# A change to a kernel

A Trainium2 kernel in raw Bass. Each change is traced through the code before it is run; then its result is given, and at the end why.

## The inputs

From the reference program:

~~~python
kernel_name = 'mk_decoder_preln_d2_seqx_r2_93de48'
~~~

The reference program's inputs, by name, type and shape:

~~~text
x: float32 [2, 2048, 512]
ctx_1024: float32 [2, 77, 512]
mask_BxSxS2_ff1: float32 [2, 2048, 77]
L0_attn_Wq: float32 [512, 512]
L0_attn_bq: float32 [512]
L0_attn_Wk: float32 [512, 512]
L0_attn_bk: float32 [512]
L0_attn_Wv: float32 [512, 512]
L0_attn_bv: float32 [512]
L0_xattn_Wq: float32 [512, 512]
L0_xattn_bq: float32 [512]
L0_xattn_Wk: float32 [512, 512]
L0_xattn_bk: float32 [512]
L0_xattn_Wv: float32 [512, 512]
L0_xattn_bv: float32 [512]
L0_ffn_qweights: int32 [6, 512, 512]
L0_ffn_scales: float32 [6, 512, 32]
L0_ffn_biases: float32 [6, 512]
L0_ffn_lora_a: float32 [6, 32, 512]
L0_ffn_lora_b: float32 [6, 512, 32]
L0_ffn_ln_gamma: float32 [3, 512]
L0_ffn_ln_beta: float32 [3, 512]
L1_attn_Wq: float32 [512, 512]
L1_attn_bq: float32 [512]
L1_attn_Wk: float32 [512, 512]
L1_attn_bk: float32 [512]
L1_attn_Wv: float32 [512, 512]
L1_attn_bv: float32 [512]
L1_attn_k_kernel: float32 [512, 1024]
L1_attn_k_D: float32 [512]
L1_attn_ssm_kernel: float32 [512, 1024]
L1_attn_D: float32 [512]
L1_attn_Wo: float32 [512, 512]
L1_attn_bo: float32 [512]
L1_xattn_Wq: float32 [512, 512]
L1_xattn_Wk: float32 [512, 512]
L1_xattn_Wv: float32 [512, 512]
L1_xattn_Wo: float32 [512, 512]
L1_ffn_gate_kernel: float32 [512, 64]
L1_ffn_w0: float32 [64, 512, 1024]
L1_ffn_w1: float32 [64, 512, 1024]
L1_ffn_wo: float32 [64, 1024, 512]
~~~

## The kernel

This version passes the check below. Parts that the changes do not touch are left out, as marked.

~~~python
import numpy as np
import concourse.bass as bass
from concourse import mybir
from contextlib import ExitStack
F32 = mybir.dt.float32
I32 = mybir.dt.int32
U32 = mybir.dt.uint32
ALU = mybir.AluOpType
ACT = mybir.ActivationFunctionType
AX = mybir.AxisListType
P = 128
B, S, D = 2, 2048, 512
N = B * S
KD = D // P
TJ = 4
CH = TJ * P
NC = N // CH
# ... lines 18 to 83 left out
class Front:
# ... lines 85 to 136 left out
    def normalise(self, dve, c, p, extra=()):
        for j in range(TJ):
            self.normalise_tile(dve, c, p, j, extra)
# ... lines 140 to 147 left out
    def turn(self, pe, c, p, ident, nb=2):
        for j in range(TJ):
            self.turn_tile(pe, c, p, j, ident, nb)
    def turn_tile(self, pe, c, p, j, ident, nb=2):
        if self.norm:
            pe.wait_ge(*self.xn_done(c, j + 1))
        elif j == 0:
# ... lines 155 to 160 left out
    def keep(self, act, c, p, used, nb=2):
        act.wait_ge(*used)
        for j in range(TJ):
            self.keep_tile(act, c, p, j, nb)
# ... lines 165 to 169 left out
def stage_attention(nc, x_in, x_out, ident_d, tri_d, wqT, wkT, wv, bq, bk, bv):
    NJ = S // P
    with Stage(nc, "at") as st:
# ... lines 173 to 245 left out
        after = lambda b, g, it: b * NW + WIDE.index((g, it)) + 1
# ... lines 247 to 267 left out
        def _(sp):
            def load_x(b, ci):
                c = b * CB + ci
                if b and ci < 2:
                    sp.wait_ge(wide_mm, after(b - 1, 0, NJ - 1))
                    st.plain(sp)
                elif ci >= 2:
                    sp.wait_ge(base_done, c - 1)
                    st.plain(sp)
                sp.dma_start(x[:, ci % 2], chunk_rows(x_in, c)).then_inc(x_in_s[ci % 2], 16)
# ... lines 278 to 283 left out
            load_x(0, 0)
# ... lines 285 to 287 left out
            load_x(0, 1)
# ... lines 289 to 291 left out
            for b in range(B):
                load_x(b, 2)
                load_x(b, 3)
                store(b, 0)
                if b + 1 < B:
                    load_x(b + 1, 0)
                    load_x(b + 1, 1)
# ... lines 299 to 320 left out
        def _(dve):
# ... lines 322 to 332 left out
            def normalise(c):
                p = c % 2
                dve.wait_ge(rs_done, c + 1)
                if c >= 2:
                    dve.wait_ge(x_mm, part(c - 2, TJ - 1))
                    dve.wait_ge(base_done, c - 1)
                    dve.wait_ge(prod_done, part(c - 2, TJ - 1))
                if c and c % CB == 0:
                    dve.wait_ge(wide_mm, after(c // CB - 1, 1, NJ - 1))
                for j in range(TJ):
                    dve.tensor_scalar(xn[:, p, j, :], x[:, p, j, :], mv[:, p, j, 0:1], rs[:, p, j:j + 1],
                                      ALU.subtract, ALU.mult).then_inc(xn_done, 1)
# ... lines 345 to 371 left out
            normalise(0)
            stats(1)
            normalise(1)
# ... lines 375 to 383 left out
            for b in range(B):
                for ci in (2, 3):
                    stats(b * CB + ci)
                    normalise(b * CB + ci)
                    shift(b * CB + ci)
                for j in range(NJ):
# ... lines 390 to 410 left out
                    if b + 1 < B and j >= 12:
# ... lines 412 to 414 left out
                        else:
                            normalise(c)
# ... lines 417 to 420 left out
        def _(act):
            def keep(c):
                for j in range(TJ):
                    act.wait_ge(x_mm, part(c, j))
                    t = (c % CB) * TJ + j
                    act.activation(xT[:, :, t * P:(t + 1) * P], ps[:, j % 2, :].rearrange("p (k t) -> p k t", k=KD), ACT.Copy).then_inc(xT_done, 1)
# ... lines 427 to 437 left out
            keep(0)
            act.wait_ge(u_set, 2)
            for b in range(B):
                for ci in range(1, CB):
                    keep(b * CB + ci)
# ... lines 443 to 456 left out
                if b + 1 < B:
                    keep((b + 1) * CB)
        @block.tensor
        def _(pe):
            def turn(c):
                for j in range(TJ):
                    pe.wait_ge(xn_done, part(c, j))
                    if part(c, j) > 2:
                        pe.wait_ge(xT_done, part(c, j) - 2)
                    for k in range(KD):
                        i = pe.transpose(ps[:, j % 2, k * P:(k + 1) * P], xn[:, c % 2, j, k * P:(k + 1) * P], ident[:, :])
                    i.then_inc(x_mm, 1)
# ... lines 469 to 510 left out
            turn(0)
            pe.wait_ge(m_set, KD)
            pe.wait_ge(u_set, 3)
            for b in range(B):
                for ci in range(1, CB):
                    turn(b * CB + ci)
# ... lines 517 to 536 left out
                if b + 1 < B:
                    turn((b + 1) * CB)
# ... lines 539 to 587 left out
def stage_cross(nc, st, ahead, nxt, x_in, x_out, mask_d, biased=False, wo=None, xn_out=None):
# ... lines 589 to 599 left out
    with st:
# ... lines 601 to 672 left out
        for g in range(-U, G + LO + 1):
            for c in range(NC):
                for t in range(TJ):
                    if turn_step(c, t) == g:
                        side.append(("turn", c * TJ + t))
# ... lines 678 to 682 left out
        def freed(events, n):
            kind, i = events[n]
            return {"turn": xT_done, "q": q_done, "out": y_done}[kind], i + 1
# ... lines 686 to 688 left out
        def _(sp):
            def load_x(c):
                sp.dma_start(x[:, c % XR], chunk_rows(x_in, c)).then_inc(x_ld[c % XR], 16)
# ... lines 692 to 696 left out
            load_x(1)
# ... lines 698 to 701 left out
            load_x(2)
            load_x(3)
# ... lines 704 to 706 left out
            for c in range(NC):
# ... lines 708 to 725 left out
                if c + XR < NC:
                    load_x(c + XR)
# ... lines 728 to 780 left out
        def _(dve):
# ... lines 782 to 792 left out
            def normalise(c, t):
                p = c % 2
                dve.wait_ge(rs_done, c + 1)
                if c >= 2:
                    dve.wait_ge(x_mm, part(c - 2, t))
                dve.tensor_scalar(xn[:, p, t, :], x[:, c % XR, t, :], mv[:, p, t, 0:1], rs[:, p, t:t + 1],
                                  ALU.subtract, ALU.mult).then_inc(xn_done, 1)
# ... lines 800 to 803 left out
            def score(g):
# ... lines 805 to 811 left out
                if masked(g):
                    if not gated:
                        dve.wait_ge(mask_set, c + 1)
                    elif g == 0:
# ... lines 816 to 864 left out
            for t in range(TJ):
                normalise(0, t)
# ... lines 867 to 875 left out
            for g in range(G + LO + 2):
# ... lines 877 to 881 left out
                if g < G:
                    score(g)
                    if u < TJ and c + 1 < NC:
                        normalise(c + 1, u)
# ... lines 886 to 897 left out
        def _(act):
            def keep(c, t):
                act.wait_ge(x_mm, part(c, t))
                if t == 0 and c >= 2:
                    act.wait_ge(q_mm, part(c - 2, KD - 1))
                act.activation(xT[:, c % 2, :, t * P:(t + 1) * P], ps[:, 5, :].rearrange("p (k t) -> p k t", k=KD), ACT.Copy).then_inc(xT_done, 1)
# ... lines 904 to 930 left out
            for t in range(TJ):
                keep(0, t)
            for m in range(KD):
                keep_q(0, m)
            for g in range(G + LV):
# ... lines 936 to 942 left out
                for c in range(1, NC):
                    for t in range(TJ):
                        if turn_step(c, t) == g:
                            keep(c, t)
# ... lines 947 to 961 left out
        def _(pe):
            def turn(c, t):
                n = side_at["turn", c * TJ + t]
                pe.wait_ge(xn_done, part(c, t))
                if n:
                    pe.wait_ge(*freed(side, n - 1))
                for k in range(KD):
                    i = pe.transpose(ps[:, 5, k * P:(k + 1) * P], xn[:, c % 2, t, k * P:(k + 1) * P], ident[:, :])
                i.then_inc(x_mm, 1)
# ... lines 971 to 1038 left out
            for t in range(TJ):
                turn(0, t)
# ... lines 1041 to 1046 left out
            for g in range(G + LO + 1):
# ... lines 1048 to 1051 left out
                for c in range(1, NC):
                    for t in range(TJ):
                        if turn_step(c, t) == g:
                            turn(c, t)
# ... lines 1056 to 1094 left out
def stage_ffn(nc, st, nxt, x_in, x_out, bias, gamma, beta):
    NB = 3
    NS = NB * NC
# ... lines 1098 to 1101 left out
    with st:
# ... lines 1103 to 1126 left out
        rows_in = st.sem("rows_in")
        b1_in = st.sem("b1_in")
        lora_mm = st.sem("lora_mm")
        scaled = st.sem("scaled")
        w_done = st.sem("w_done")
        w_t_done = st.sem("w_t_done")
        w_s_done = st.sem("w_s_done")
        g_t_done = st.sem("g_t_done")
        h_s_done = st.sem("h_s_done")
        bn_done = st.sem("bn_done")
        mv_done = st.sem("mv_done")
        var_done = st.sem("var_done")
        rs_done = st.sem("rs_done")
        xn_done = st.sem("xn_done")
        x_mm = st.sem("x_mm")
        hT_set = st.sem("hT_set")
        bn2_done = st.sem("bn2_done")
        mv2_done = st.sem("mv2_done")
        var2_done = st.sem("var2_done")
        rs2_done = st.sem("rs2_done")
        z_done = st.sem("z_done")
        g_mm = st.sem("g_mm")
        g_done = st.sem("g_done")
        p1_mm, p2_mm, p3_mm, p4_mm, p5_mm, p6_mm, p7_mm = (st.sem(f"p{i}_mm") for i in range(1, 8))
        c11_set, c12_set, c22_set = st.sem("c11_set"), st.sem("c12_set"), st.sem("c22_set")
        c11_done, c12_done, c21_done, c22_done = (st.sem(f"c{i}_done") for i in (11, 12, 21, 22))
        o_mm = st.sem("o_mm")
        o_done = st.sem("o_done")
        base_done = st.sem("base_done")
        stored = [st.sem("stored0"), st.sem("stored1")]
        block = st.ctx.enter_context(nc.Block())
        FIRST, SECOND, WHOLE = range(3)
        X2, X3, X4 = range(3)
        S1, S2, S4, S3 = range(4)
        TILES = (0, 2, 1, 3)
        LAST = (NB - 1) * NC
        units = [(FIRST, 0, tb) for tb in range(2)]
        for s in range(NS):
            if s + 1 < NS:
                units += [(FIRST, s + 1, tb) for tb in range(2)]
            units += [(SECOND if s < LAST else WHOLE, s, tb) for tb in range(2)]
        unit_at = {u: g for g, u in enumerate(units)}
        fast_before = [sum(k != WHOLE for k, _, _ in units[:g]) for g in range(len(units) + 1)]
        nth = lambda kind, s, tb: fast_before[unit_at[kind, s, tb]] + 1
        part = lambda s, u: s * TJ + u + 1
        seq = lambda s, j: s * TJ + TILES.index(j) + 1
        whole_part = lambda s, u: (s - LAST) * TJ + u + 1
        QUARTERS = [(b, i, k) for b in range(NB) for i in range(2) for k in range(KD)]
# ... lines 1175 to 1181 stand in the diff
            return tickets.setdefault(key, len(tickets))
        for s in range(-1, NS):
            for j in TILES:
                ticket(("x", 0, TILES.index(j)) if s < 0 else ("g", s, j))
            for tb in range(2):
                for n in at_step[s][2 * tb:2 * tb + 2] if s < 0 else ():
                    ticket(("l", n))
                for j in (2 * tb, 2 * tb + 1) if s + 2 < NC else ():
                    ticket(("x", s + 2, j))
            for n in at_step.get(s, ()) if s >= 0 else ():
                ticket(("l", n))
        ticket_key = {t: k for k, t in tickets.items()}
        side_bank = lambda key: 6 + tickets[key] % 2
        def side_free(key):
            t = tickets[key] - 2
            if t < 0:
                return []
            k = ticket_key[t]
            return [{"x": lambda c, j: (hT_set, part(c, j)), "g": lambda s, j: (g_done, seq(s, j)), "l": lambda n: (w_done, n + 1)}[k[0]](*k[1:])]
        def rows(s, u=None):
            c = s % NC
            return slice(c * CH, (c + 1) * CH) if u is None else slice(c * CH + u * P, c * CH + (u + 1) * P)
        lora_bank = lambda n: n if n < KD else side_bank(("l", n))
        lo, hi = slice(0, HW), slice(HW, D)
        def chunk_set(s):
            n = nth(SECOND, s, 1)
            return [(c11_done, n), (c12_done, n), (c22_done, n), (c21_done, n)]
        @block.sync
        def _(sp):
            def load_x(c):
                if c >= 2:
                    sp.wait_ge(xn_done, part(c - 2, TJ - 1))
                    st.plain(sp)
                sp.dma_start(x[:, c % 2], chunk_rows(x_in, c)).then_inc(x_in_s[c % 2], 16)
            def load_w(b, i):
                n = 2 * b + i
                if n:
                    sp.wait_ge(scaled, KD * n)
                    st.plain(sp)
                if n > 1 and i == 0:
                    sp.wait_ge(lora_mm, KD * n)
# ... lines 1223 to 1233 stand in the diff
            load_x(2)
            load_x(3)
            load_w(1, 0)
            for c in range(4, NC):
                load_x(c)
            load_w(1, 1)
            load_w(2, 0)
            sp.wait_ge(c21_done, nth(FIRST, NC - 1, 1))
            st.plain(sp)
            sp.dma_start(b0[:, 0], row(bias[2 * NB - 1])).then_inc(b1_in, 16)
            load_w(2, 1)
            sp.wait_ge(xn_done, part(NC - 1, TJ - 1))
            st.plain(sp)
            for c in range(2):
                sp.dma_start(x[:, c], chunk_rows(x_in, c)).then_inc(x_in_s[c], 16)
            for c in range(NC):
                s = LAST + c
                if c < NC - 1:
                    sp.wait_ge(o_done, whole_part(s, TJ - 1))
                    st.plain(sp)
                    sp.dma_start(chunk_rows(x_out, c), xn[:, c % 2]).then_inc(stored[c % 2], 16)
                else:
                    for u in range(TJ):
                        sp.wait_ge(o_done, whole_part(s, u))
                        st.plain(sp)
                        sp.dma_start(chunk_rows(x_out, c)[:, u, :], xn[:, c % 2, u, :]).then_inc(nxt.tail, 16)
                if c == NC - 3:
                    sp.wait_ge(stored[0], 16)
                    st.plain(sp)
                    nxt.early(sp)
                if c + 2 < NC:
                    sp.wait_ge(base_done, c + 1)
                    st.plain(sp)
                    sp.dma_start(x[:, c % 2], chunk_rows(x_in, c + 2)).then_inc(x_in_s[c % 2], 16)
            sp.wait_ge(stored[0], 16 * (NC // 2))
            sp.wait_ge(stored[1], 16 * (NC // 2 - 1))
        @block.gpsimd
        def _(pool):
            pool.memset(half[:, :], -0.5).then_inc(half_set, 1)
            pool.wait_ge(half_set, 1)
            def rstd(c):
                p = c % 2
                pool.wait_ge(mv_done, part(c, TJ - 1))
                if c >= 2:
                    pool.wait_ge(xn_done, part(c - 2, TJ - 1))
                pool.tensor_scalar(rs[:, p], mv[:, p, :, 1], EPS, None, ALU.add).then_inc(var_done, 1)
                pool.tensor_scalar(nm[:, p], mv[:, p, :, 0], -1.0, None, ALU.mult).then_inc(var_done, 1)
                pool.wait_ge(var_done, 2 * c + 2)
# ... lines 1282 to 1340 left out
            for s in range(-1, NS):
                if 0 <= s < LAST:
                    mix_hidden(s)
                if s + 1 < NS:
                    rstd2(s + 1, 0)
                if s >= 0 and s + 1 < NS:
                    rstd2(s + 1, 1)
                if s + 2 < NS:
# ... lines 1349 to 1358 left out
        def _(dve):
            def row_stats(c, j):
                p = c % 2
                if j == 0:
                    dve.wait_ge(x_in_s[p], 16 * (c // 2 + 1))
                dve.bn_stats(bn[:, p, j, :], x[:, p, j, :]).then_inc(bn_done, 1)
            def row_moments(c):
                p = c % 2
                if c >= 2:
                    dve.wait_ge(rs_done, 2 * c - 2)
                    dve.wait_ge(xn_done, part(c - 2, TJ - 1))
                for j in range(TJ):
                    dve.wait_ge(bn_done, part(c, j))
                    dve.bn_aggr(mv[:, p, j, :], bn[:, p, j, :]).then_inc(mv_done, 1)
            def dequantise(n):
                b, i, k = QUARTERS[n]
                if k == 0:
                    dve.wait_ge(q_in, 16 * (1 + KD) * (2 * b + i + 1))
                dst = w[:, b % 2, i, k, :]
                if b == 2 and k == 0:
                    dve.wait_ge(p4_mm, nth(FIRST if i == 0 else SECOND, NC - 1, 1))
                dve.scalar_tensor_tensor(dst, qi[:, k, :], 7.5, sc[:, k, :], ALU.subtract, ALU.mult).then_inc(scaled, 1)
                dve.wait_ge(scaled, n + 1)
                dve.wait_ge(lora_mm, n + 1)
                dve.scalar_tensor_tensor(dst, dst, 1.0 / 7.5, ps[:, lora_bank(n), :], ALU.mult, ALU.add).then_inc(w_done, 1)
            def mix_first(b):
                v = w[:, b % 2, 0]
                b11, b12, b21, b22 = v[:, 0:HK, lo], v[:, 0:HK, hi], v[:, HK:KD, lo], v[:, HK:KD, hi]
                dve.wait_ge(w_done, KD * (2 * b + 1))
                if b:
                    dve.wait_ge(p4_mm, nth(FIRST, b * NC - 1, 1))
                dve.tensor_tensor(w_t[:, X3], b22, b12, ALU.subtract).then_inc(w_t_done, 1)
                dve.wait_ge(w_t_done, 4 * b + 1)
                dve.tensor_tensor(b12, b12, b11, ALU.subtract).then_inc(w_t_done, 1)
                dve.wait_ge(w_t_done, 4 * b + 2)
                dve.tensor_tensor(w_t[:, X2], b22, b12, ALU.subtract).then_inc(w_t_done, 1)
                dve.wait_ge(w_t_done, 4 * b + 3)
                dve.tensor_tensor(w_t[:, X4], b21, w_t[:, X2], ALU.subtract).then_inc(w_t_done, 1)
            def mix_second(b):
                v = w[:, b % 2, 1]
                a11, a21, a12, a22 = v[:, 0:HK, lo], v[:, 0:HK, hi], v[:, HK:KD, lo], v[:, HK:KD, hi]
                dve.wait_ge(w_done, KD * (2 * b + 2))
                if b:
                    dve.wait_ge(p4_mm, nth(SECOND, b * NC - 1, 1))
                dve.tensor_tensor(w_s[:, X3], a11, a21, ALU.subtract).then_inc(w_s_done, 1)
                dve.wait_ge(w_s_done, 4 * b + 1)
                dve.tensor_tensor(a21, a21, a22, ALU.add).then_inc(w_s_done, 1)
                dve.wait_ge(w_s_done, 4 * b + 2)
                dve.tensor_tensor(w_s[:, X2], a21, a11, ALU.subtract).then_inc(w_s_done, 1)
                dve.wait_ge(w_s_done, 4 * b + 3)
                dve.tensor_tensor(w_s[:, X4], a12, w_s[:, X2], ALU.subtract).then_inc(w_s_done, 1)
            def hidden_stats(s, j):
                n = nth(FIRST, s, j % 2)
                dve.wait_ge(c11_done if j < 2 else c21_done, n)
                dve.wait_ge(c12_done if j < 2 else c22_done, n)
                dve.bn_stats(bn2[:, j, :], y[:, j, :]).then_inc(bn2_done, 1)
            def hidden_moments(s, tb):
                n = 2 * s + tb
                dve.wait_ge(bn2_done, 2 * n + 2)
                if s:
                    dve.wait_ge(rs2_done, 2 * (n - 2) + 2)
                for i in range(2):
                    dve.bn_aggr(mv2[:, tb, i, :], bn2[:, tb + 2 * i, :]).then_inc(mv2_done, 1)
            def work(g, slot):
                kind, s, tb = units[g]
                if kind == FIRST:
                    c = s + 2
                    if s == 0 and slot == 0:
                        for n in at_step[-1][2 * tb:2 * tb + 2]:
                            dequantise(n)
# ... lines 1429 to 1434 stand in the diff
                        hidden_stats(s, slot)
                    if tb == 1 and slot == 2:
# ... lines 1437 to 1446 stand in the diff
                    c = s + 3
                    if tb == 0 and s + 1 < NS:
                        if slot == 0:
                            hidden_stats(s + 1, 1)
# ... lines 1451 to 1456 stand in the diff
                        if c < NC:
# ... lines 1458 to 1465 stand in the diff
                    return [y[:, tb + 2 * r, half_] for r in range(2) for half_ in (lo, hi)]
                first = rows(s).start
                return [hT[:, tb + 2 * r, first + h * HW:first + (h + 1) * HW] for r in range(2) for h in range(2)]
            def plus_bias(g, dst, bank, right, lower):
                kind, s, tb = units[g]
                if kind == FIRST:
                    return dve.tensor_tensor(dst, bank, b0[:, s // NC, hi if right else lo], ALU.add)
                u = tb + 2 * lower
                return dve.scalar_tensor_tensor(dst, bank, b1c[:, s // NC, u:u + 1], dst, ALU.add, ALU.add)
            def c21(g):
                dve.wait_ge(p4_mm, fast_before[g] + 1)
                plus_bias(g, places(g)[2], ps[:, g % 2, 0:HW], 0, 1).then_inc(c21_done, 1)
            def evict(g):
                kind, s, tb = units[g]
                n = fast_before[g] + 1
                a, b, e = ps[:, g % 2, 0:HW], ps[:, 2 + g % 2, 0:HW], ps[:, 4 + g % 2, 0:HW]
                d11, d12, d21, d22 = places(g)
                dve.wait_ge(p1_mm, n)
                if kind == FIRST and s:
                    dve.wait_ge(g_mm, seq(s - 1, tb))
                plus_bias(g, d11, a, 0, 0).then_inc(c11_set, 1)
                if g and units[g - 1][0] != WHOLE:
                    c21(g - 1)
                work(g, 0)
                dve.wait_ge(p2_mm, n)
                dve.wait_ge(c11_set, n)
                dve.tensor_tensor(d11, b, d11, ALU.add).then_inc(c11_done, 1)
                dve.wait_ge(p5_mm, n)
                if kind == FIRST and s:
                    dve.wait_ge(g_mm, seq(s - 1, tb + 2))
                plus_bias(g, d22, e, 1, 1).then_inc(c22_set, 1)
                dve.wait_ge(p6_mm, n)
                plus_bias(g, d12, a, 1, 0).then_inc(c12_set, 1)
                dve.wait_ge(p3_mm, n)
                dve.wait_ge(c12_set, n)
                dve.tensor_tensor(d12, e, d12, ALU.add).then_inc(c12_done, 1)
                dve.wait_ge(p7_mm, n)
                dve.wait_ge(c22_set, n)
                dve.tensor_tensor(d22, a, d22, ALU.add).then_inc(c22_done, 1)
                work(g, 2)
            def evict_whole(g):
                _, s, tb = units[g]
                c = s - LAST
                for i in range(2):
                    u = 2 * tb + i
                    dve.wait_ge(o_mm, whole_part(s, u))
                    if u == 0:
                        dve.wait_ge(base_done, c + 1)
                    o = xn[:, c % 2, u, :]
                    dve.tensor_tensor(o, ps[:, 2 * i + g % 2, :], o, ALU.add).then_inc(o_done, 1)
                    if i == 0 and units[g - 1][0] != WHOLE:
                        c21(g - 1)
                    work(g, 2 * i)
# ... lines 1519 to 1530 stand in the diff
                    evict_whole(g)
                else:
                    evict(g)
        @block.scalar
        def _(act):
            def normalise(c):
                p = c % 2
                act.wait_ge(rs_done, 2 * c + 2)
                if c >= 2:
                    act.wait_ge(x_mm, part(c - 2, TJ - 1))
                for j in range(TJ):
                    act.activation(xn[:, p, j, :], x[:, p, j, :], ACT.Identity,
                                   bias=nm[:, p, j:j + 1], scale=rs[:, p, j:j + 1]).then_inc(xn_done, 1)
            def normal(s, tb):
                act.wait_ge(rs2_done, 2 * (2 * s + tb) + 2)
                for i in range(2):
                    j = tb + 2 * i
                    act.activation(y[:, j, :], y[:, j, :], ACT.Identity,
                                   bias=nm2[:, tb, i:i + 1], scale=rs2[:, tb, i:i + 1]).then_inc(z_done, 1)
            def keep(c, j):
                act.wait_ge(x_mm, part(c, j))
                act.activation(hT[:, :, rows(c, j)], ps[:, side_bank(("x", c, j)), :].rearrange("p (k t) -> p k t", k=KD), ACT.Copy).then_inc(hT_set, 1)
            def gelu(s, j):
                b = s // NC
                act.wait_ge(g_mm, seq(s, j))
                if s and j == TILES[0]:
                    if s - 1 < LAST:
                        act.wait_ge(p4_mm, nth(SECOND, s - 1, 1))
                    else:
                        act.wait_ge(o_mm, whole_part(s - 1, TJ - 1))
                for k in range(KD):
                    i = act.activation(gT[:, k, j * P:(j + 1) * P], ps[:, side_bank(("g", s, j)), k * P:(k + 1) * P], ACT.Gelu,
                                       bias=bet[:, b, k:k + 1], scale=gam[:, b, k:k + 1])
                i.then_inc(g_done, 1)
            normalise(0)
            for j in range(TJ):
                keep(0, j)
            normalise(1)
            act.wait_ge(rows_in, 16 * 12)
            act.wait_ge(st.tail, 16 * TJ)
            for s in range(-1, NS):
# ... lines 1572 to 1585 stand in the diff
                for free in side_free(key):
                    pe.wait_ge(*free)
                return ps[:, side_bank(key), :]
            def turn(c, j):
                pe.wait_ge(xn_done, part(c, j))
                bank = side(("x", c, j))
                for k in range(KD):
                    i = pe.transpose(bank[:, k * P:(k + 1) * P], xn[:, c % 2, j, k * P:(k + 1) * P], ident[:, :])
                i.then_inc(x_mm, 1)
            def turn_g(s, j):
                pe.wait_ge(z_done, seq(s, j))
                bank = side(("g", s, j))
                for k in range(KD):
                    i = pe.transpose(bank[:, k * P:(k + 1) * P], y[:, j, k * P:(k + 1) * P], ident[:, :])
                i.then_inc(g_mm, 1)
            def lora(n):
                b, i, k = QUARTERS[n]
                span = slice(k * st.R, (k + 1) * st.R)
                if i == 0 and k == 0:
                    pe.wait_ge(lora_in, 32 * KD * (b + 1))
                bank = ps[:, n, :] if n < KD else side(("l", n))
                pe.matmul(bank, la_s[span, i, :], lb_s[span, i, :], start=True, stop=True).then_inc(lora_mm, 1)
            def product(bank, lhs, rhs, first):
                for k in range(HK):
                    i = pe.matmul(bank[:, 0:HW], lhs[:, k], rhs[:, k], start=first and k == 0, stop=k == HK - 1, skip_group_check=not first)
                return i
            def operands(g):
                kind, s, tb = units[g]
                v = w[:, s // NC % 2, kind]
                mine, next_ = slice(tb * P, (tb + 1) * P), slice(HW + tb * P, HW + (tb + 1) * P)
                if kind == FIRST:
                    h = lambda k, u: hT[:, k:k + HK, rows(s, u)]
                    return {1: (h(0, tb), v[:, 0:HK, lo]), 2: (h(HK, tb), v[:, HK:KD, lo]), 4: (h(HK, tb + 2), w_t[:, X4]),
                            5: (h_s[:, tb, S1], v[:, 0:HK, hi]), 6: (h_s[:, tb, S2], w_t[:, X2]),
                            3: (h_s[:, tb, S4], v[:, HK:KD, hi]), 7: (h_s[:, tb, S3], w_t[:, X3])}
                return {1: (v[:, 0:HK, mine], gT[:, 0:HK, lo]), 2: (v[:, HK:KD, mine], gT[:, HK:KD, lo]), 4: (v[:, HK:KD, next_], g_t[:, X4]),
                        5: (v[:, 0:HK, next_], gT[:, 0:HK, hi]), 6: (w_s[:, X2, :, mine], g_t[:, X2]),
                        3: (w_s[:, X4, :, mine], gT[:, HK:KD, hi]), 7: (w_s[:, X3, :, mine], g_t[:, X3])}
            def p4(g):
                kind, s, tb = units[g]
                if kind == SECOND and tb == 0:
                    pe.wait_ge(g_t_done, 4 * s + 4)
                pe.wait_ge(c22_done, fast_before[g] + 1)
                product(ps[:, g % 2], *operands(g)[4], False).then_inc(p4_mm, 1)
            def bank_a_free(g):
                if g < 2:
                    return
                kind, s, tb = units[g - 2]
                if kind == WHOLE:
                    pe.wait_ge(o_done, whole_part(s, 2 * tb))
                else:
                    pe.wait_ge(c21_done, fast_before[g - 2] + 1)
            def bank_b_free(g):
                if g < 2:
                    return
                kind, s, tb = units[g - 2]
                if kind == WHOLE:
                    pe.wait_ge(o_done, whole_part(s, 2 * tb + 1))
                else:
                    pe.wait_ge(c11_done, fast_before[g - 2] + 1)
            def bank_e_free(g):
                prior = [h for h in range(g - 2, -1, -2) if units[h][0] != WHOLE]
                if prior:
                    pe.wait_ge(c12_done, fast_before[prior[0]] + 1)
            def side_work(g, slot):
                kind, s, tb = units[g]
                if kind == FIRST:
# ... lines 1653 to 1667 stand in the diff
                n = fast_before[g] + 1
                ab, bb, eb = ps[:, g % 2], ps[:, 2 + g % 2], ps[:, 4 + g % 2]
                op = operands(g)
                if tb == 0:
                    if kind == FIRST:
                        if b == 0:
                            pe.wait_ge(hT_set, part(s, TJ - 1))
                        else:
                            for done in chunk_set(s - NC):
                                pe.wait_ge(*done)
                        if s % NC == 0:
                            pe.wait_ge(w_done, KD * (2 * b + 1))
                    else:
                        pe.wait_ge(g_done, part(s, TJ - 1))
                        if s % NC == 0:
                            pe.wait_ge(w_done, KD * (2 * b + 2))
                bank_a_free(g)
                product(ab, *op[1], True).then_inc(p1_mm, 1)
                if g and units[g - 1][0] != WHOLE:
                    p4(g - 1)
                side_work(g, 0)
                bank_b_free(g)
                product(bb, *op[2], True).then_inc(p2_mm, 1)
                bank_e_free(g)
                if kind == FIRST:
                    pe.wait_ge(h_s_done, 4 * (2 * s + tb) + 1)
                    if s % NC == 0 and tb == 0:
                        pe.wait_ge(w_t_done, 4 * (b + 1))
                elif tb == 0:
                    pe.wait_ge(g_t_done, 4 * s + 2)
                    if s % NC == 0:
                        pe.wait_ge(w_s_done, 4 * (b + 1))
                product(eb, *op[5], True).then_inc(p5_mm, 1)
                side_work(g, 1)
                if kind == FIRST:
                    pe.wait_ge(h_s_done, 4 * (2 * s + tb) + 2)
                elif tb == 0:
                    pe.wait_ge(g_t_done, 4 * s + 3)
                pe.wait_ge(c11_set, n)
                product(ab, *op[6], False).then_inc(p6_mm, 1)
                side_work(g, 2)
                if kind == FIRST:
                    pe.wait_ge(h_s_done, 4 * (2 * s + tb) + 3)
                pe.wait_ge(c22_set, n)
                product(eb, *op[3], False).then_inc(p3_mm, 1)
                if kind == FIRST:
                    pe.wait_ge(h_s_done, 4 * (2 * s + tb) + 4)
                pe.wait_ge(c12_set, n)
                product(ab, *op[7], False).then_inc(p7_mm, 1)
# ... lines 1717 to 1736 left out
            for n in range(KD):
                lora(n)
            pe.wait_ge(ident_in, 16)
            turn_idle(pe, ps[:, 6], ident, 12)
            for j in range(TJ):
                turn(0, j)
            for g in range(len(units)):
                if units[g][:2] == (WHOLE, NS - 1) and units[g][2] == 0:
                    for j in TILES:
                        turn_g(NS - 1, j)
# ... lines 1747 to 1762 left out
def stage_project(nc, st, nxt, x_in, outs, ws, biases):
# ... lines 1764 to 1768 left out
    UC = 4
    W = NC * UC
    ident, ident_in = st.ident, st.ident_in
    with st:
# ... lines 1773 to 1846 left out
        def _(dve):
# ... lines 1848 to 1861 left out
            def ahead(c, slot):
                if c >= NC:
                    return
                if slot < 4:
                    moments(c, slot)
                elif slot < 6:
                    gather(c, 2 * slot - 8)
                    gather(c, 2 * slot - 7)
                elif slot < 10:
                    f.normalise_tile(dve, c, c % 2, slot - 6)
            def spare(i):
# ... lines 1873 to 1875 left out
                elif i == T3:
# ... lines 1877 to 1884 left out
            def evict(g):
                c, tb, n = unit(g)
                p, q, slot = c % 2, g % 2, g % UC * 3
# ... lines 1888 to 1893 left out
                if g:
                    c21(g - 1)
                    ahead(c + 1, slot)
# ... lines 1897 to 1901 left out
                if g:
                    ahead(c + 1, slot + 1)
# ... lines 1904 to 1917 left out
                for i in range(0 if g == 0 else slot + 2, slot + 3):
                    ahead(c + 1, i)
            f.stats(dve, 0, 0)
            f.normalise(dve, 0, 0)
# ... lines 1922 to 1931 left out
        def _(act):
            f.xT_done.start(act)
            f.keep(act, 0, 0, f.xT_done(-1))
            for c in range(1, NC):
                if c >= 2:
                    act.wait_ge(p4_mm, (c - 1) * UC)
                f.keep(act, c, c % 2, f.xT_done(c - 1))
        @block.tensor
        def _(pe):
# ... lines 1941 to 1958 left out
            f.turn(pe, 0, 0, ident)
# ... lines 1960 to 2004 left out
def transform_tables():
# ... lines 2006 to 2013 left out
    for r, g in enumerate(RORDER):
        turn = np.pi * (2 * g + 1) * j / 32
        for ri, w in enumerate((np.cos(turn), np.sin(turn))):
# ... lines 2017 to 2053 left out
def stage_conv(nc, st, k_in, v_in, kv_d, y_out, kkT, ssT):
# ... lines 2055 to 2067 left out
    with st:
# ... lines 2069 to 2137 left out
        def _(sp):
            def load_x(n):
                hh, conv, b, s = steps[n]
                if n >= 2:
                    sp.wait_ge(aux_mm, unit_at["split", n - 2, 7] + 1)
                    st.plain(sp)
                if b is None:
                    src = half_rows((kkT, ssT)[conv], hh)
                elif conv == 0:
                    src = seg_rows(k_in, n)
                else:
                    e = seg_of[n] - 4
                    sp.wait_ge(stored[e % 3], 16 * (e // 3 + 1))
                    st.plain(sp)
                    src = seg_rows(kv_d, n)
                sp.dma_start(xin[:, n % 2], src).then_inc(x_in[n % 2], 16)
# ... lines 2154 to 2185 left out
            for n in range(NST + 1):
                for q in range(4):
# ... lines 2188 to 2191 left out
                    if q == 0 and n + 2 < NST and n == 0:
                        load_x(2)
                    if q == 2 and n + 3 < NST:
                        load_x(n + 3)
# ... lines 2196 to 2203 left out
        def _(act):
# ... lines 2205 to 2222 left out
            for n in range(NST + 1):
                for q in range(4):
                    if n < NST:
# ... lines 2226 to 2232 left out
                        elif s == 0:
# ... lines 2234 to 2369 left out
def stage_gated_out(nc, tag, nxt, x_in, y_in, q_in, x_out, ident_d, wo, bo):
    with Stage(nc, tag) as st:
# ... lines 2372 to 2442 left out
        def _(dve):
            f.xn_done.start(dve)
            o_done.start(dve)
            def gated(c, p, j):
                if isinstance(c, int) and c == 0:
                    dve.wait_ge(first_in[j], 32)
                elif j == 0:
# ... lines 2450 to 2468 left out
        def _(act):
# ... lines 2470 to 2473 left out
            def main(c, p, more):
                if more:
                    f.keep(act, c + 1, 1 - p, o_mm(c - 1))
            over_whole(act, NC, lambda: f.keep(act, 0, 0, o_mm(-2)), main)
        @block.tensor
        def _(pe):
# ... lines 2480 to 2491 left out
            def first():
                turn_idle(pe, ps[:, 0], ident, 24)
                f.turn(pe, 0, 0, ident)
# ... lines 2495 to 2497 left out
NTL = N // P
# ... lines 2499 to 2502 left out
NSLOT = 2 * N // G + NE
# ... lines 2504 to 2520 left out
    st.before = st.sb("before", [P, P])
# ... lines 2522 to 2539 left out
def stage_route(nc, st, nxt, xn_d, table, own_d, out_d):
    E3 = [P, TJ, NE]
    TE = TJ * NE
    ident, gate_s, before, iota, region, step_buf, tiles, token, pad = st.ident, st.gate, st.before, st.iota, st.region, st.step_buf, st.tiles, st.token, st.pad
    consts_in, x_in = st.consts_in, st.x_in
    part = lambda c, t: c * TJ + t + 1
    with st:
# ... lines 2547 to 2564 left out
        slot = st.sb("slot", [P, 2, NTL], U32)
# ... lines 2566 to 2621 left out
        def _(pool):
# ... lines 2623 to 2628 left out
            for c in range(NC):
                for i in range(2):
                    pool.wait_ge(slot_done, 2 * c + i + 1)
                    for j in range(TJ):
                        t = c * TJ + j
                        pool.indirect_dma_start(out=table, out_offset=bass.IndirectOffsetOnAxis(ap=slot[:, i, t:t + 1], axis=0),
                                                in_=tw[:, i, t, :], in_offset=None).then_inc(scattered[i], 16)
        @block.vector
        def _(dve):
# ... lines 2638 to 2676 left out
            def place(c):
# ... lines 2678 to 2686 left out
                for i in range(2):
                    step(dve.tensor_tensor(work[:, :, :], oh[:, p, i], rank[:, :, :], ALU.mult))
                    step(dve.tensor_reduce(slot_f[:, i], work[:, :, :], AX.X, ALU.add))
                    dve.tensor_copy(slot[:, i, mine], slot_f[:, i]).then_inc(slot_done, 1)
# ... lines 2691 to 2743 left out
        def _(act):
            def keep(c):
                if c >= 2:
                    act.wait_ge(l_mm, part(c - 2, TJ - 1))
                for j in range(TJ):
                    act.wait_ge(t_mm, part(c, j))
                    act.activation(xT[:, c % 2, :, j * P:(j + 1) * P], ps[:, 6 + j % 2, :].rearrange("p (k t) -> p k t", k=KD),
                                   ACT.Copy).then_inc(xT_done, 1)
            keep(0)
            for c in range(NC):
                if c + 1 < NC:
                    keep(c + 1)
# ... lines 2756 to 2771 left out
        def _(pe):
            pe.wait_ge(consts_in, 16 * (8 + KD))
            def turn(c):
                pe.wait_ge(x_in[c % RX], 16 * (c // RX + 1))
                for j in range(TJ):
                    if part(c, j) > 2:
                        pe.wait_ge(xT_done, part(c, j) - 2)
                    for k in range(KD):
                        i = pe.transpose(ps[:, 6 + j % 2, k * P:(k + 1) * P], x[c % RX][:, j, k * P:(k + 1) * P], ident[:, :])
                    i.then_inc(t_mm, 1)
# ... lines 2782 to 2805 left out
            turn(0)
            logits(0)
            for c in range(NC):
                if c + 1 < NC:
                    turn(c + 1)
# ... lines 2811 to 2852 left out
def stage_experts(nc, st, xn_d, table, out_d):
# ... lines 2854 to 2856 left out
    NS = NSLOT
    ident, part, own, shelf, consts_in, w_in = st.ident, st.part, st.own, st.shelf, st.consts_in, st.w_in
    raw, raw_in, raw_x, raw_x_in, entry, own_in = st.raw, st.raw_in, st.raw_x, st.raw_x_in, st.entry, st.own_in
    with st:
# ... lines 2861 to 2888 left out
        def rounds(eng, first, main):
            n = eng.value_load(own[0:1, 3 * NS:3 * NS + 1], min_val=2 * N // G // 4 - 1, max_val=NS // 4 - 1)
# ... lines 2891 to 2900 left out
        def _(sp):
            def load(e, b, ended):
                expert = entry(sp, e + (3 * NS + 1 + NE), NE - 1)
# ... lines 2904 to 2915 left out
            last_tile = lambda e: entry(sp, e + (3 * NS + 1 - NBUF), NS)
# ... lines 2917 to 3163 left out
~~~

## The check

Each version is built for the chip and then run in the instruction-level simulator with its race detector on. The run must end, and the outputs must be finite and agree with the reference within bounds. A version can fail by a data race, a semaphore race, a deadlock, NaN or inf, wrong values, a read of memory that it has not written, or a refusal by the build. The simulator fills memory that was never written with NaN and refuses most reads of bytes that still belong to an earlier tile.

## Change 1, to the kernel above

~~~diff
--- before.py
+++ after.py
@@ -1175,7 +1175,7 @@
         at_step = {-1: list(range(KD, 2 * KD))}
         for n, (b, i, k) in enumerate(QUARTERS):
             if b:
-                s = b * NC - 7 + k if i == 0 else b * NC - 2 + k // 2
+                s = b * NC - 7 + k if i == 0 else b * NC - 3 + 2 * (k // 2)
                 at_step.setdefault(s, []).append(n)
         tickets = {}
         def ticket(key):
@@ -1223,11 +1223,11 @@
                     st.plain(sp)
                 st.load_w(sp, b, i)
             row = lambda v: v.rearrange("(o n) -> o n", o=1).to_broadcast([P, D])
+            load_x(1)
             for b in range(NB):
                 sp.dma_start(b0[:, b], row(bias[2 * b])).then_inc(rows_in, 16)
                 for dst, v in ((b1c, bias[2 * b + 1]), (gam, gamma[b]), (bet, beta[b])):
                     sp.dma_start(dst[:, b], v.rearrange("(k p) -> p k", p=P), allow_slow_non_contiguous=True).then_inc(rows_in, 16)
-            load_x(1)
             load_w(0, 1)
             sp.wait_ge(st.tail, 16 * TJ)
             st.plain(sp)
@@ -1429,6 +1429,12 @@
                     if tb == 0 and s == 1 and slot == 0:
                         hidden_stats(0, 3)
                         hidden_moments(0, 1)
+                    if tb == 0 and s == 1 and slot == 0:
+                        row_stats(2, 2)
+                        row_stats(2, 3)
+                        row_moments(2)
+                    if tb == 1 and s == 1 and slot == 0:
+                        mix_second(0)
                     if tb == 0 and c < NC:
                         row_stats(c, slot // 2)
                     if tb == 1:
@@ -1437,10 +1443,6 @@
                         hidden_moments(s, 0)
                         if s == 0:
                             hidden_stats(0, 1)
-                            row_stats(2, 2)
-                            row_stats(2, 3)
-                            row_moments(2)
-                            mix_second(0)
                         if s - 1 == NC:
                             mix_second(1)
                 else:
@@ -1451,6 +1453,8 @@
                         if slot == 2:
                             hidden_stats(s + 1, 3)
                             hidden_moments(s + 1, 1)
+                            if s in (NC - 2, 2 * NC - 2):
+                                mix_first(s // NC + 1)
                     if tb == 1 and c < NC:
                         row_stats(c, 2 + slot // 2)
                     if tb == 1 and slot == 2:
@@ -1458,8 +1462,6 @@
                             row_moments(c)
                         for n in at_step.get(s, ()):
                             dequantise(n)
-                        if s in (NC - 2, 2 * NC - 2):
-                            mix_first(s // NC + 1)
             def places(g):
                 kind, s, tb = units[g]
                 if kind == FIRST:
@@ -1519,12 +1521,14 @@
             for j in range(TJ):
                 row_stats(0, j)
             row_moments(0)
-            for n in range(KD):
+            for n in range(KD // 2):
                 dequantise(n)
-            mix_first(0)
             for j in range(TJ):
                 row_stats(1, j)
             row_moments(1)
+            for n in range(KD // 2, KD):
+                dequantise(n)
+            mix_first(0)
             dve.wait_ge(rows_in, 16 * 12)
             for g in range(len(units)):
                 if units[g][0] == WHOLE:
@@ -1572,14 +1576,15 @@
                 for j in TILES:
                     if s >= 0:
                         gelu(s, j)
-                for j in range(TJ):
+                if 0 <= s < NC - 2:
+                    normalise(s + 2)
+                for tb in range(2):
                     if s + 2 < NC:
-                        keep(s + 2, j)
-                if s + 1 < NS:
-                    for tb in range(2):
-                        normal(s + 1, tb)
-                if s + 3 < NC:
-                    normalise(s + 3)
+                        for j in (2 * tb, 2 * tb + 1):
+                            keep(s + 2, j)
+                    if s + 1 < NS and (s >= 0 or tb == 1):
+                        for i in range(2) if s < 0 else (tb,):
+                            normal(s + 1, i)
         @block.tensor
         def _(pe):
             def side(key):
@@ -1653,15 +1658,19 @@
                     if slot == 0 and s == 0:
                         for n in at_step[-1][2 * tb:2 * tb + 2]:
                             lora(n)
-                    if tb == 0 and slot < 2 and s:
-                        for j in TILES[2 * slot:2 * slot + 2]:
+                    if tb == 0 and s:
+                        for j in (TILES[0:2], TILES[2:3], TILES[3:4])[slot]:
                             turn_g(s - 1, j)
-                    if slot == 2 and s + 1 < NC:
+                    if slot == 2 and s == 0:
                         for j in (2 * tb, 2 * tb + 1):
-                            turn(s + 1, j)
-                elif slot == 0 and tb == 1:
-                    for n in at_step.get(s, ()):
-                        lora(n)
+                            turn(1, j)
+                else:
+                    if slot == 1 - tb and s + 2 < NC:
+                        for j in (2 * tb, 2 * tb + 1):
+                            turn(s + 2, j)
+                    if slot == 1 and tb == 1:
+                        for n in at_step.get(s, ()):
+                            lora(n)
             def fast(g):
                 kind, s, tb = units[g]
                 b = s // NC
~~~

### Trace

**Step 1, the hunks in order.** (NC=8, NB=3, NS=24, LAST=16, KD=TJ=4.)
- a. `at_step`: the i==1 quarters go to steps 5,5,7,7 (b=1) and 13,13,15,15 (b=2) instead of 6,6,7,7 and 14,14,15,15. Touches `tickets`, banks 6/7, `lora_mm`, `scaled`, `w_done`.
- b. `load_x(1)` moves ahead of the twelve row DMAs on SP.
- c. `row_stats(2,2..3)` and `row_moments(2)` move from FIRST(0,1) slot 2 to FIRST(1,0) slot 0; `mix_second(0)` moves to FIRST(1,1) slot 0.
- d. `mix_first(1)` and `mix_first(2)` move from SECOND(s,1) slot 2 to SECOND(s,0) slot 2, s=6 and 14.
- e. DVE prologue: dequantise 0,1; rows of chunk 1; dequantise 2,3; `mix_first(0)`.
- f. ACT: `normalise(s+2)` after the gelus; keeps and normals interleaved by tb.
- g. PE: `turn_g` spread over slots 0,1,2; `turn(s+2)` moves into SECOND(s); the loras move to slot 1.

**Step 2, does PE order still match the tickets?** The ticket table gives x(0)=0..3; l4,l5=4,5; x(1,0..1)=6,7; l6,l7=8,9; x(1,2..3)=10,11; then for each s: g(s) in order 0,2,1,3, x(s+2,0..3), l.
- PE: FIRST(0,0) issues lora 4,5 in slot 0 and turn(1,0..1) in slot 2. FIRST(0,1) issues lora 6,7 and turn(1,2..3).
- FIRST(1,0) issues g(0,0),g(0,2) / g(0,1) / g(0,3). SECOND(0,0) slot 1 issues turn(2,0..1); SECOND(0,1) slot 0 issues turn(2,2..3), and slot 1 would issue loras.
- Middle, s=5: g(5) in FIRST(6,0), x(7) in SECOND(5,*), then lora 12,13 in SECOND(5,1) slot 1. Last, s=15: g(15), then l22,l23.

The two orders are the same, so each `t = tickets[key] - 2` names the last user of that bank, and `side_free` waits for its evictor. Banks 6 and 7 are never refilled early.

**Step 3, first trips: can FIRST(1,0) stall on chunk 2?** DVE runs `pe`-fed `p1_mm`, then `dve.wait_ge(g_mm, seq(s - 1, tb))`, before `work(g, 0)`, which now holds `row_moments(2)`.
- g_mm ≥ 1 needs turn_g(0,0), hence z_done 1, hence `normal(0,0)` on ACT, hence pool's `rstd2(0,0)`.
- ACT at s=-1 now does keep(1,0..1), keep(1,2..3), normal(0,0), normal(0,1); `normalise(2)` is no longer called there.
- Pool must not wait for `rstd(2)` before `rstd2(0,0)`. The loop's s=-1 trip opens with `rstd2(s + 1, 0)`. The `rstd` calls themselves are in lines left out; a call ahead of that would hang, but nothing printed puts one there.
- `hidden_moments(0,1)`, which feeds normal(0,1), was already in this slot and stands before the new block.

PE slot 1 then gets z_done 3 for turn_g(0,1), and its bank needs gelu(0,0), which ACT has reached. Slot 2's turn_g(0,3) needs gelu(0,2). FIRST(1,1) needs g_mm 3 and 4, both issued within FIRST(1,0). No cycle appears.

**Step 4, bn and mv counts.** `row_stats` order is now chunk 0, chunk 1, (2,0),(2,1) in FIRST(0,0), then (2,2),(2,3) in FIRST(1,0), and only then (3,0), because the new block stands above `row_stats(c, slot // 2)`. So `bn_done` 12 means chunk 2 complete. mv_done likewise runs chunk by chunk. In the prologue, chunk 1 follows chunk 0 with only dequantise between. The counts hold.

**Step 5, normalise one iteration later.** ACT s=0..5 normalises c=2..7, so all chunks are covered.
- SP's load_x(4) waits xn_done 12, given after gelu(0,*); DVE reads chunk 4 in FIRST(2,0), later than gelu(0,*).
- `row_moments(4)` in SECOND(1,1) waits xn_done of chunk 2, already given; `row_moments(5)` in SECOND(2,1) waits chunk 3, normalised in ACT s=1.
- Overwriting `xn[:, p]` waits `x_mm, part(c - 2, TJ - 1)`: turn(c-2) was issued in SECOND(c-4,1), or earlier for the first chunks.

Both the buffer reuse and the progress hold.

**Step 6, middle trip s=1 on ACT and PE.** gelu(1,*) is fed by FIRST(2,0). normalise(3) needs rs_done 8, from row_moments(3) in SECOND(0,1) slot 2. turn(3,0..1) in SECOND(1,0) slot 1 needs gelu of tiles 1 and 3. keep(3,0..1) follows, then normal(2,0), whose moments came in FIRST(2,1) slot 2. turn(3,2..3) waits hT_set of tiles 0 and 1. keep(3,2..3) follows, then normal(2,1), whose moments come in SECOND(1,0) slot 2. FIRST(3,0) then waits `hT_set, part(s, TJ - 1)`. Could normal(2,0) standing before keep(3,2) block PE? Pool's `mix_hidden(1)` precedes `rstd2(2,0)`, but needs g_done, which ACT has already given. Nothing here waits on a later PE unit.

**Step 7, earlier loras at s=5 and 13.** dequantise(12) needs `q_in` from load_w(1,1), which waits scaled 12, reached at SECOND(4,1); SP's preceding load_x(7) needs xn of chunk 5, ACT s=3. For b=2, load_w(2,1) waits scaled 20, reached at s=12, before s=13.

Two loras share SECOND(5,1): their banks wait hT_set (7,2) and (7,3). DVE dequantises in slot 2 and PE's next side use, turn_g(6,0), waits w_done 13, with that DVE slot requiring no product later than p7 of SECOND(5,1). The destination `w[:, 1, 1]` is fresh; for b=2 the `p4_mm, nth(... SECOND, NC - 1, 1)` wait protects `w[:, 0, 1]`. `w_done` still rises in n order.

**Step 8, the moved mixes.** mix_second(0) needs w_done 8, given in FIRST(0,1); its consumer waits `w_s_done, 4` at SECOND(0,0)'s p5, after FIRST(1,1). p1 and p2 there read only a11/a12 columns, and p5, which reads the in-place a21, follows the wait.

mix_first(1) waits p4_mm of FIRST(7,1). PE issues that p4 in SECOND(6,0) right after p1, so slot 2 of the same unit is late enough. w_done 12 came at s=4. FIRST(8,0) waits w_t_done 8. For b=2, w_done 20 came at s=12. All ordered.

**Step 9, prologue and SP.** PE issues lora 0..3 unaided, so dequantise 0,1 proceed. row_stats(1) needs load_x(1), now issued earlier than before and still ahead of load_w(0,1), which waits scaled 4. Banks 0..3 are overwritten only after `w_done, KD * (2 * b + 1)`. No printed wait stood between load_x(1)'s old and new places, and the row DMAs share no destination with it; `rows_in` still totals 192.

**Step 10, weighing.** Slot indices 0..2 fit the three-entry tuple, and on WHOLE units `s + 2 < NC` is false and `at_step` is empty. The Trainium skill's PSUM page asks that accesses of two engines to one bank be ordered; `side_free` does that. The riskiest new access is `row_moments(2)` behind the g_mm wait, closed by `rstd2(s + 1, 0)` opening pool's first trip, with the unseen `rstd` calls the remaining doubt. A pass is forecast.

Verdict before the run: it passes the check (chance of passing: 85 in 100).

### Result

The version passed the check. It also gave the right result on a Trainium2 chip.

## Why change 1 passed

A near version failed with a data race:

~~~text
RaceCondition: Single-core race (core 0)
READ(ff_bn) without proper synchronization with prior op WRITE(ff_bn) which is DVE instruction #970, but this READ is only synchronized with DVE instructions through #967.
Prior Instruction I-8816 : DVE BNStats out=[dt.float32@ff_bn_set+12:[[48, 128], [1, 6]]] in=[dt.float32@ff_x_set+1024:[[4096, 128], [1, 512]]]  update:S[ff_bn_done]++1
Current Instruction I-8825 : DVE BNStatsAggregate wait:S[ff_bn_done]>=11 out=[dt.float32@ff_mv_set+4:[[16, 128], [1, 2]]] in=[dt.float32@ff_bn_set+12:[[48, 128], [1, 6]]]  update:S[ff_mv_done]++1
~~~

From that version to this one:

~~~diff
--- before.py
+++ after.py
@@ -1430,5 +1430,5 @@
                         hidden_stats(0, 3)
                         hidden_moments(0, 1)
-                    if tb == 0 and s == 1 and slot == 2:
+                    if tb == 0 and s == 1 and slot == 0:
                         row_stats(2, 2)
                         row_stats(2, 3)
~~~

`row_moments` waits on a count: `dve.wait_ge(bn_done, part(c, j))` holds only if the `row_stats` calls run chunk by chunk. The place most easily broken is FIRST(1,0), where DVE both finishes chunk 2 and starts chunk 3.

In this version `if tb == 0 and s == 1 and slot == 0:` runs `row_stats(2, 2)` and `row_stats(2, 3)` above `row_stats(c, slot // 2)` of the same slot, so the eleventh increment belongs to (2,2) and the twelfth to (2,3). The starting kernel had the same order because it ran them in slot 2 of FIRST(0,1), the unit just before the one that runs (3,0).

In the near version, with `slot == 2`, slot 0 ran `row_stats(3, 0)` first, which gave increment eleven. `row_moments(2)` at j=2 then met `bn_done>=11` while (2,2), the twelfth, was unordered. The message names this pair: BNStats writing `ff_bn_set+12` (p=0, j=2) and BNStatsAggregate waiting for 11. The order known through #967 likely comes from the wait on `c12_set`, whose increment belongs to the third compute instruction before #970.

The deciding rule, from the code and the message: a count proves a write only if no other increment can stand in for its own. The Trainium skill's VectorE page agrees that issue order on that engine does not make a same-engine read-after-write safe.

The trace in hindsight. The forecast was right. Step 4 decided it: "because the new block stands above `row_stats(c, slot // 2)`", so "`bn_done` 12 means chunk 2 complete". That is exactly the order the near version lost. 

Step 3 rested on the left-out `rstd` calls and said so; the pass settles that no hang arises there. Step 10 named `row_moments(2)` as the riskiest access but credited the Pool order rather than the `bn_done` order that step 4 had closed.

To carry over. When a block that increments a shared count moves between slots, list every increment of that semaphore in its new order, and check that the n-th one still belongs to the write that the wait for n protects.
